# Rescheduling the hidden-layer blocks, transposes and score row around the last two batch chunks of the DLRM tower

A Trainium2 kernel in raw Bass, reviewed for correctness before it was run.

## The reference

~~~python
import numpy as np
import jax
import jax.numpy as jnp
def _softmax(x, axis=-1):
    return jax.nn.softmax(x, axis=axis)
def _gelu(x):
    return jax.nn.gelu(x, approximate=True)
def _silu(x):
    return jax.nn.silu(x)
def _sigmoid(x):
    return jax.nn.sigmoid(x)
def _layernorm(x, axis=-1, eps=1e-05):
    m = jnp.mean(x, axis=axis, keepdims=True)
    v = jnp.var(x, axis=axis, keepdims=True)
    return (x - m) / jnp.sqrt(v + eps)
def _scatter_add(tgt, idx, src, axis=0):
    return tgt.at[idx].add(src)
def _segment_sum(src, seg, n):
    return jax.ops.segment_sum(src, seg, n)
kernel_name = 'mk_dlrm_tower_d1_rec_r8_636a32'
def setup_inputs(seed: int=0):
    np.random.seed(seed)
    _w = jnp.asarray
    def _rec_inputs():
        import jax
        import jax.numpy as jnp
        _tk = jax.random.key(seed)
        dense_ctx = jax.random.normal(jax.random.fold_in(_tk, 190), (512, 16), jnp.float32)
        ids = jnp.stack([jax.random.randint(jax.random.fold_in(_tk, 200 + f), (512,), 0, v, jnp.int32) for f, v in enumerate([1250, 12500, 125000, 1000, 1000, 1250, 1250, 1000, 1000, 1250, 1250, 12500, 1000, 1000, 12500, 12500, 1000, 1250, 1250, 1000, 1000, 1250, 12500, 1250, 12500, 1250, 1000])], axis=1)
        tbl_0 = 0.05 * jax.random.normal(jax.random.fold_in(_tk, 500 + 0), (1250, 128), jnp.float32)
        tbl_1 = 0.05 * jax.random.normal(jax.random.fold_in(_tk, 500 + 1), (12500, 128), jnp.float32)
        tbl_2 = 0.05 * jax.random.normal(jax.random.fold_in(_tk, 500 + 2), (125000, 128), jnp.float32)
        tbl_3 = 0.05 * jax.random.normal(jax.random.fold_in(_tk, 500 + 3), (1000, 128), jnp.float32)
        tbl_4 = 0.05 * jax.random.normal(jax.random.fold_in(_tk, 500 + 4), (1000, 128), jnp.float32)
        tbl_5 = 0.05 * jax.random.normal(jax.random.fold_in(_tk, 500 + 5), (1250, 128), jnp.float32)
        tbl_6 = 0.05 * jax.random.normal(jax.random.fold_in(_tk, 500 + 6), (1250, 128), jnp.float32)
        tbl_7 = 0.05 * jax.random.normal(jax.random.fold_in(_tk, 500 + 7), (1000, 128), jnp.float32)
        tbl_8 = 0.05 * jax.random.normal(jax.random.fold_in(_tk, 500 + 8), (1000, 128), jnp.float32)
        tbl_9 = 0.05 * jax.random.normal(jax.random.fold_in(_tk, 500 + 9), (1250, 128), jnp.float32)
        tbl_10 = 0.05 * jax.random.normal(jax.random.fold_in(_tk, 500 + 10), (1250, 128), jnp.float32)
        tbl_11 = 0.05 * jax.random.normal(jax.random.fold_in(_tk, 500 + 11), (12500, 128), jnp.float32)
        tbl_12 = 0.05 * jax.random.normal(jax.random.fold_in(_tk, 500 + 12), (1000, 128), jnp.float32)
        tbl_13 = 0.05 * jax.random.normal(jax.random.fold_in(_tk, 500 + 13), (1000, 128), jnp.float32)
        tbl_14 = 0.05 * jax.random.normal(jax.random.fold_in(_tk, 500 + 14), (12500, 128), jnp.float32)
        tbl_15 = 0.05 * jax.random.normal(jax.random.fold_in(_tk, 500 + 15), (12500, 128), jnp.float32)
        tbl_16 = 0.05 * jax.random.normal(jax.random.fold_in(_tk, 500 + 16), (1000, 128), jnp.float32)
        tbl_17 = 0.05 * jax.random.normal(jax.random.fold_in(_tk, 500 + 17), (1250, 128), jnp.float32)
        tbl_18 = 0.05 * jax.random.normal(jax.random.fold_in(_tk, 500 + 18), (1250, 128), jnp.float32)
        tbl_19 = 0.05 * jax.random.normal(jax.random.fold_in(_tk, 500 + 19), (1000, 128), jnp.float32)
        tbl_20 = 0.05 * jax.random.normal(jax.random.fold_in(_tk, 500 + 20), (1000, 128), jnp.float32)
        tbl_21 = 0.05 * jax.random.normal(jax.random.fold_in(_tk, 500 + 21), (1250, 128), jnp.float32)
        tbl_22 = 0.05 * jax.random.normal(jax.random.fold_in(_tk, 500 + 22), (12500, 128), jnp.float32)
        tbl_23 = 0.05 * jax.random.normal(jax.random.fold_in(_tk, 500 + 23), (1250, 128), jnp.float32)
        tbl_24 = 0.05 * jax.random.normal(jax.random.fold_in(_tk, 500 + 24), (12500, 128), jnp.float32)
        tbl_25 = 0.05 * jax.random.normal(jax.random.fold_in(_tk, 500 + 25), (1250, 128), jnp.float32)
        tbl_26 = 0.05 * jax.random.normal(jax.random.fold_in(_tk, 500 + 26), (1000, 128), jnp.float32)
        _rk = jax.random.fold_in(_tk, 7)
        W_top1 = 0.0521996 * jax.random.normal(jax.random.fold_in(_tk, 801), (367, 512), jnp.float32)
        W_top2 = 0.0441942 * jax.random.normal(jax.random.fold_in(_tk, 802), (512, 256), jnp.float32)
        W_top3 = 0.0625 * jax.random.normal(jax.random.fold_in(_tk, 803), (256, 1), jnp.float32)
        b_top1 = jnp.zeros((512,), jnp.float32)
        b_top2 = jnp.zeros((256,), jnp.float32)
        return (dense_ctx, ids, tbl_0, tbl_1, tbl_2, tbl_3, tbl_4, tbl_5, tbl_6, tbl_7, tbl_8, tbl_9, tbl_10, tbl_11, tbl_12, tbl_13, tbl_14, tbl_15, tbl_16, tbl_17, tbl_18, tbl_19, tbl_20, tbl_21, tbl_22, tbl_23, tbl_24, tbl_25, tbl_26, W_top1, b_top1, W_top2, b_top2, W_top3)
    dense_ctx, ids, tbl_0, tbl_1, tbl_2, tbl_3, tbl_4, tbl_5, tbl_6, tbl_7, tbl_8, tbl_9, tbl_10, tbl_11, tbl_12, tbl_13, tbl_14, tbl_15, tbl_16, tbl_17, tbl_18, tbl_19, tbl_20, tbl_21, tbl_22, tbl_23, tbl_24, tbl_25, tbl_26, W_top1, b_top1, W_top2, b_top2, W_top3 = _rec_inputs()
    def _L0_rec_setup():
        import jax, jax.numpy as jnp
        import numpy as np
        NUM_FEATURES = 27
        EMBED_DIM = 128
        BATCH = 4096
        key = jax.random.key(seed)
        inputs = jax.random.normal(key, (BATCH, NUM_FEATURES, EMBED_DIM), dtype=jnp.float32)
        return {'inputs': inputs}
    _L0_rec_all = _L0_rec_setup()
    _L0_rec_in = {k: v for k, v in _L0_rec_all.items() if k in ()}
    del _L0_rec_all
    return {'dense_ctx': dense_ctx, 'ids': ids, 'tbl_0': tbl_0, 'tbl_1': tbl_1, 'tbl_2': tbl_2, 'tbl_3': tbl_3, 'tbl_4': tbl_4, 'tbl_5': tbl_5, 'tbl_6': tbl_6, 'tbl_7': tbl_7, 'tbl_8': tbl_8, 'tbl_9': tbl_9, 'tbl_10': tbl_10, 'tbl_11': tbl_11, 'tbl_12': tbl_12, 'tbl_13': tbl_13, 'tbl_14': tbl_14, 'tbl_15': tbl_15, 'tbl_16': tbl_16, 'tbl_17': tbl_17, 'tbl_18': tbl_18, 'tbl_19': tbl_19, 'tbl_20': tbl_20, 'tbl_21': tbl_21, 'tbl_22': tbl_22, 'tbl_23': tbl_23, 'tbl_24': tbl_24, 'tbl_25': tbl_25, 'tbl_26': tbl_26, 'W_top1': W_top1, 'b_top1': b_top1, 'W_top2': W_top2, 'b_top2': b_top2, 'W_top3': W_top3}
def reference(dense_ctx, ids, tbl_0, tbl_1, tbl_2, tbl_3, tbl_4, tbl_5, tbl_6, tbl_7, tbl_8, tbl_9, tbl_10, tbl_11, tbl_12, tbl_13, tbl_14, tbl_15, tbl_16, tbl_17, tbl_18, tbl_19, tbl_20, tbl_21, tbl_22, tbl_23, tbl_24, tbl_25, tbl_26, W_top1, b_top1, W_top2, b_top2, W_top3):
    import jax
    import jax.numpy as jnp
    def _L0_rec_ref(inputs):
        import jax, jax.numpy as jnp
        import numpy as np
        NUM_FEATURES = 27
        EMBED_DIM = 128
        BATCH = 4096
        interactions = jnp.einsum('bnd,bmd->bnm', inputs, inputs)
        n = inputs.shape[1]
        i, j = jnp.triu_indices(n, k=1)
        return interactions[:, i, j]
    e = jnp.stack([tbl_0[ids[:, 0]], tbl_1[ids[:, 1]], tbl_2[ids[:, 2]], tbl_3[ids[:, 3]], tbl_4[ids[:, 4]], tbl_5[ids[:, 5]], tbl_6[ids[:, 6]], tbl_7[ids[:, 7]], tbl_8[ids[:, 8]], tbl_9[ids[:, 9]], tbl_10[ids[:, 10]], tbl_11[ids[:, 11]], tbl_12[ids[:, 12]], tbl_13[ids[:, 13]], tbl_14[ids[:, 14]], tbl_15[ids[:, 15]], tbl_16[ids[:, 16]], tbl_17[ids[:, 17]], tbl_18[ids[:, 18]], tbl_19[ids[:, 19]], tbl_20[ids[:, 20]], tbl_21[ids[:, 21]], tbl_22[ids[:, 22]], tbl_23[ids[:, 23]], tbl_24[ids[:, 24]], tbl_25[ids[:, 25]], tbl_26[ids[:, 26]]], axis=1)
    z = _L0_rec_ref(e)
    z = z.reshape(z.shape[0], -1)
    h = jnp.concatenate([z, dense_ctx], axis=1)
    h = jnp.maximum(h @ W_top1 + b_top1, 0.0)
    h = jnp.maximum(h @ W_top2 + b_top2, 0.0)
    y = h @ W_top3
    return y
_drawn_inputs = setup_inputs
def setup_inputs(seed=0):
    import zlib
    import numpy as np
    out = dict(_drawn_inputs(seed))
    spreads = {'b_top1': (0.0, 0.1), 'b_top2': (0.0, 0.1)}
    factors = {}
    for name, (base, spread) in spreads.items():
        noise = np.random.default_rng([zlib.crc32(name.encode()), seed]).standard_normal(out[name].shape)
        drawn = base * np.exp(spread * noise) if base else spread * noise
        out[name] = jnp.asarray(drawn.astype(out[name].dtype))
    for name, factor in factors.items():
        out[name] = (out[name] * factor).astype(out[name].dtype)
    return out
~~~

## The kernel before

This version passed the check below.

~~~python
from contextlib import ExitStack
import concourse.bass as bass
from concourse import mybir
F32 = mybir.dt.float32
F32R = mybir.dt.float32r
I32 = mybir.dt.int32
U32 = mybir.dt.uint32
ALU = mybir.AluOpType
ACT = mybir.ActivationFunctionType
P = 128
QUAD = 32
QUADS = P // QUAD
BANK = 512
TGROUP = 4
PICK_ROWS = 8
ROWBUFS = 3
WARMUP = 12
TILES = 4
PICKED = (3, 4, 7, 8, 12, 13, 16, 19, 20)
def low_columns(features):
    return features - 1 - QUADS * TILES
def pair_place(lower, upper, features):
    low = low_columns(features)
    if upper > low:
        return (upper - low - 1) % QUADS, lower, (upper - low - 1) // QUADS
    return (upper - 1) // (TILES - 1), moved_row(features) + lower, (upper - 1) % (TILES - 1)
def moved_row(features):
    return features - 1 - QUADS
def slot_order(features):
    return list(PICKED) + [t for t in range(features) if t not in PICKED]
def dlrm_tower(nc, ids, ids_picked, dense, picked, gathered, w1, b1, w2, b2, w3, out):
    K = len(picked)
    F = K + len(gathered)
    CHUNKS = ids.shape[1]
    DROWS, B = dense.shape[1:]
    D = gathered[0].shape[1]
    H1 = w1.shape[2]
    H2 = w2.shape[2]
    OB1, OB2 = H1 // P, H2 // P
    PR = picked[0].shape[0] // PICK_ROWS
    BLOCKS = P // QUADS
    REGION = 2 * (BANK // P)
    REGIONS = BLOCKS // REGION
    assert D == P and B == CHUNKS * P == BANK and F <= QUAD - DROWS and OB1 == 4 and OB2 == 2
    LOW = low_columns(F)
    MOVED = moved_row(F)
    PER_QUADRANT = TILES - 1
    MOVES = -(-LOW // PER_QUADRANT)
    assert 0 < LOW <= QUADS * PER_QUADRANT and MOVED + LOW <= QUAD and CHUNKS == ROWBUFS + 1
    assert w1.shape[1] == TILES
    GROUPS = [(a, min(a + TGROUP, F)) for a in range(K, F, TGROUP)]
    NG = len(GROUPS)
    LASTK = PICK_ROWS - 1
    HALFK = PICK_ROWS // 2
    def low_after(i):
        return HALFK if i > 0 else LASTK
    assert K >= TILES and K >= NG and NG % 2 == 1
    with ExitStack() as ctx:
        def sb(name, shape, dt=F32):
            return ctx.enter_context(nc.sbuf_tensor(name, shape, dt))
        def ps(name, shape):
            return ctx.enter_context(nc.psum_tensor(name, shape, F32))
        def sem(name):
            return ctx.enter_context(nc.semaphore(name))
        idx = sb("idx", [P, CHUNKS, F - K], I32)
        rows = sb("rows", [P, ROWBUFS, F - K, D])
        embT = sb("embT", [P, CHUNKS, BLOCKS, QUADS, QUAD])
        pairs = sb("pairs", [P, TILES, B])
        stage = sb("stage", [LOW, 2, LOW, P])
        ident = sb("ident", [P, P])
        w1_sb = sb("w1_sb", [P, TILES, H1])
        w2_sb = sb("w2_sb", [P, OB1, H2])
        w3_sb = sb("w3_sb", [P, OB2])
        b1_sb = sb("b1_sb", [P, OB1])
        b2_sb = sb("b2_sb", [P, OB2])
        zero = sb("zero", [P, 1])
        h1 = sb("h1", [P, 2, OB1, P])
        h2 = sb("h2", [P, 2, OB2, P])
        y_sb = sb("y_sb", [1, B])
        rownum = sb("rownum", [PR, PICK_ROWS])
        wanted = sb("wanted", [PR, 2, B], I32)
        table = sb("table", [PR, 2, PICK_ROWS, D])
        high = sb("high", [PR, 2, PICK_ROWS, D], F32R)
        low = sb("low", [PR, 2, PICK_ROWS, D], F32R)
        onehot = sb("onehot", [PR, 2, PICK_ROWS, B], F32R)
        last_negated = sb("last_negated", [PR, 1])
        one = sb("one", [PR, 1])
        off = sb("off", [PR, B])
        tp = [ps(f"tp{i}", [P, TGROUP, P]) for i in range(2)]
        gram = [ps(f"gram{i}", [P, REGION, P]) for i in range(2)]
        acc = [ps(f"acc{i}", [P, BANK]) for i in range(2)]
        s_ids = sem("s_ids")
        s_w1 = sem("s_w1")
        s_small = sem("s_small")
        s_dense = sem("s_dense")
        s_y = sem("s_y")
        s_rownum = sem("s_rownum")
        s_table = [sem(f"s_table{i}") for i in range(2)]
        s_wanted = [sem(f"s_wanted{i}") for i in range(2)]
        s_gath = [[sem(f"s_gath{c}_{q}") for q in range(NG)] for c in range(CHUNKS)]
        s_zeroident = sem("s_zeroident")
        s_zero = sem("s_zero")
        s_ident = sem("s_ident")
        s_padded = sem("s_padded")
        s_cleared = sem("s_cleared")
        s_onehot = sem("s_onehot")
        s_lasthot = sem("s_lasthot")
        s_consts = sem("s_consts")
        s_negated = sem("s_negated")
        s_off = sem("s_off")
        s_high = sem("s_high")
        s_low = sem("s_low")
        s_pick = sem("s_pick")
        s_pickout = sem("s_pickout")
        s_tp = sem("s_tp")
        s_emb = [sem(f"s_emb{i}") for i in range(2)]
        s_gram = sem("s_gram")
        s_pairs = [sem(f"s_pairs_{e}") for e in ("dve", "act")]
        s_moved = [sem(f"s_moved{i}") for i in range(2)]
        s_h1 = sem("s_h1")
        s_h1out = [sem(f"s_h1out{i}") for i in range(2)]
        s_h2 = sem("s_h2")
        s_h2out = [sem(f"s_h2out{i}") for i in range(2)]
        s_yacc = sem("s_yacc")
        s_yout = sem("s_yout")
        def h1_bank(o):
            return acc[o][:, 0:P] if o < 2 else gram[o - 2][:, 0, :]
        def emb_out(copy, n):
            a, b = GROUPS[n % NG]
            return copy(embT[:, n // NG, :, :, a:b].rearrange("d g s t -> d s g t"),
                        tp[n % 2][:, 0:b - a, :].rearrange("d t (s g) -> d s g t", s=QUADS))
        def pairs_out(copy, c, h, quadrants):
            for s in quadrants:
                b0 = s * BLOCKS + h * REGION
                rows_of = gram[h % 2][QUAD * s:QUAD * s + F]
                for j in range(QUADS):
                    at = s * (F - 1) + LOW + j
                    copy(pairs[QUAD * j:QUAD * j + F, :, c * P + b0:c * P + b0 + REGION],
                         rows_of[:, :, at:at + QUADS * (TILES - 1) + 1:QUADS].rearrange("p g r -> p r g"))
                last = copy(stage[:, c % 2, :, b0:b0 + REGION],
                            rows_of[0:LOW, :, s * (F - 1):s * (F - 1) + LOW].rearrange("p g r -> p r g"))
            return last
        H1_LAST = (2, 3, 0, 1)
        def h1_order(c):
            if c == CHUNKS - 2:
                return (early_block, *range(early_block))
            return h2_order(c)
        def h2_order(c):
            return H1_LAST if c == CHUNKS - 1 else tuple(range(OB1))
        def moved_count(c):
            return 16 * MOVES * (c // 2 + 1)
        def h1_done(c, o):
            return c * OB1 + h1_order(c).index(o) + 1
        def h1_left(c, o):
            return 2 * c + h1_order(c).index(o) // 2 + 1
        def h2_bank(c, o):
            return h1_bank(h2_order(c)[o])
        def y_bank(c):
            return acc[0][0:1, 0:P] if c < CHUNKS - 2 else tp[c % 2][0:1, 0, :]
        def groups_after(c, o):
            if c == 0:
                return range(NG + 2 + o, min(NG + 3 + o, 2 * NG))
            if c + 1 == CHUNKS:
                return []
            if c + 2 == CHUNKS and o == OB1 - 1:
                return []
            after = [range(0, 2), range(2, 3), range(3, 4), range(4, NG)][o]
            return [NG * (c + 1) + q for q in after]
        late_group = CHUNKS * NG - 1
        early_block = OB1 - 1
        assert NG == 5 and 2 * NG - (NG + 2) <= REGIONS
        block = ctx.enter_context(nc.Block())
        @block.sync
        def _(sp):
            def load_picked(i):
                if i >= 2:
                    sp.wait_ge(s_onehot, (i - 1) * LASTK)
                    sp.wait_ge(s_lasthot, i - 1)
                sp.dma_start(wanted[:, i % 2, :],
                             ids_picked[i:i + 1, :].to_broadcast([PR, B])).then_inc(s_wanted[i % 2], 16)
                if i >= 2:
                    sp.wait_ge(s_low, i - 1)
                rows_of = picked[i].rearrange("(p k) d -> p k d", k=PICK_ROWS)
                cut = PR // 16 * 16
                for a, b in ((0, cut), (cut, PR)):
                    sp.dma_start(table[a:b, i % 2, :, :], rows_of[a:b]).then_inc(s_table[i % 2], 16)
            sp.dma_start(idx[:, :, :], ids).then_inc(s_ids, 16)
            load_picked(0)
            load_picked(1)
            sp.dma_start(w2_sb[:, :, :], w2).then_inc(s_small, 16)
            sp.dma_start(w3_sb[:, :], w3).then_inc(s_small, 16)
            sp.dma_start(b1_sb[:, :], b1).then_inc(s_small, 16)
            sp.dma_start(b2_sb[:, :], b2).then_inc(s_small, 16)
            for i in range(2, K):
                load_picked(i)
            sp.dma_start(w1_sb[:, :, :], w1).then_inc(s_w1, 16)
            sp.wait_ge(s_cleared, TILES)
            for j in range(QUADS):
                top = QUAD * (j + 1)
                sp.dma_start(pairs[top - DROWS:top, TILES - 1, :], dense[j]).then_inc(s_dense, 16)
            def store_y(c):
                sp.wait_ge(s_yout, c + 1)
                sp.dma_start(out[c], y_sb[0:1, c * P:(c + 1) * P]).then_inc(s_y, 16)
            for c in range(CHUNKS):
                for e in range(2):
                    sp.wait_ge(s_pairs[e], REGIONS * (c + 1))
                for j in range(MOVES):
                    u0, u1 = PER_QUADRANT * j, min(PER_QUADRANT * (j + 1), LOW)
                    sp.dma_start(pairs[QUAD * j + MOVED:QUAD * j + MOVED + u1, 0:u1 - u0, c * P:(c + 1) * P],
                                 stage[0:u1, c % 2, u0:u1, :]).then_inc(s_moved[c % 2], 16)
                if c > 0:
                    store_y(c - 1)
            store_y(CHUNKS - 1)
            sp.wait_ge(s_y, 16 * CHUNKS)
        @block.gpsimd
        def _(pool):
            nc.gpsimd.iota(rownum[:, :], base=0, pattern=[[1, PICK_ROWS]], channel_multiplier=PICK_ROWS,
                           allow_small_or_imprecise_dtypes=True).then_inc(s_rownum, 1)
            nc.gpsimd.iota(last_negated[:, :], base=-LASTK, pattern=[[0, 1]], channel_multiplier=-PICK_ROWS,
                           allow_small_or_imprecise_dtypes=True).then_inc(s_negated, 1)
            nc.gpsimd.memset(ident[:, :], 0.0).then_inc(s_zeroident, 1)
            pool.wait_ge(s_zeroident, 1)
            nc.gpsimd.affine_select(out=ident[:, :], in_=ident[:, :], compare_op=ALU.not_equal, fill=1.0,
                                    base=0, pattern=[[-1, P]], channel_multiplier=1).then_inc(s_ident, 1)
            pool.wait_ge(s_ids, 16)
            for c in range(CHUNKS):
                if c == ROWBUFS:
                    pool.wait_ge(s_tp, NG)
                for q, (a, b) in enumerate(GROUPS):
                    for t in range(a - K, b - K):
                        pool.indirect_dma_start(
                            rows[:, c % ROWBUFS, t, :], None, gathered[t],
                            bass.IndirectOffsetOnAxis(ap=idx[:, c, t:t + 1].bitcast(U32), axis=0),
                        ).then_inc(s_gath[c][q], 16)
        @block.tensor
        def _(pe):
            def pick(i):
                pe.wait_ge(s_high, i + 1)
                if i >= 2:
                    pe.wait_ge(s_pickout, i - 1)
                for k in range(HALFK):
                    pe.wait_ge(s_onehot, i * LASTK + k + 1)
                    nc.tensor.matmul(acc[i % 2][:, :], high[:, i % 2, k, :], onehot[:, i % 2, k, :],
                                     start=(k == 0), stop=False)
                pe.wait_ge(s_low, i + 1)
                for k in range(HALFK):
                    nc.tensor.matmul(acc[i % 2][:, :], low[:, i % 2, k, :], onehot[:, i % 2, k, :],
                                     start=False, stop=False)
                for k in (LASTK, *range(HALFK, LASTK)):
                    if k == LASTK:
                        pe.wait_ge(s_lasthot, i + 1)
                    else:
                        pe.wait_ge(s_onehot, i * LASTK + k + 1)
                    for part in (high, low):
                        last = nc.tensor.matmul(acc[i % 2][:, :], part[:, i % 2, k, :], onehot[:, i % 2, k, :],
                                                start=False, stop=(k == LASTK - 1 and part is low))
                last.then_inc(s_pick, 1)
            def transposes(n):
                c, q = n // NG, n % NG
                a, b = GROUPS[q]
                pe.wait_ge(s_gath[c][q], 16 * (b - a))
                if n >= 2:
                    pe.wait_ge(s_emb[n % 2], n // 2)
                for t in range(a, b):
                    last = nc.tensor.transpose(tp[n % 2][:, t - a, :], rows[:, c % ROWBUFS, t - K, :], ident[:, :])
                last.then_inc(s_tp, 1)
            def gram_region(c, h):
                n = c * REGIONS + h
                if h < 2 and c >= 2:
                    before = c - 1 if (c, 2 + h) == (CHUNKS - 1, early_block) else c - 2
                    pe.wait_ge(s_h1out[h], h1_left(before, 2 + h))
                if n >= 2:
                    for e in range(2):
                        pe.wait_ge(s_pairs[e], n - 1)
                for i in range(REGION):
                    four = embT[:, c, h * REGION + i, :, :]
                    last = nc.tensor.matmul(
                        gram[h % 2][:, i, 0:QUADS * (F - 1)].rearrange("p (s n) -> p s n", s=QUADS),
                        four.rearrange("d s n -> d (s n)"), four[:, :, 1:F], start=True, stop=True)
                last.then_inc(s_gram, 1)
            def layer1(c, o, tiles=range(TILES)):
                if tiles[0] == 0 and c < CHUNKS - 1 or tiles[0] == TILES - 1:
                    first = tiles[0]
                else:
                    first = None
                for r in tiles:
                    last = nc.tensor.matmul(h1_bank(o), w1_sb[:, r, o * P:(o + 1) * P],
                                            pairs[:, r, c * P:(c + 1) * P], start=(r == first),
                                            stop=(r == tiles[-1] and tiles[0] == 0))
                if tiles[0] == 0:
                    last.then_inc(s_h1, 1)
            def layer2(c):
                order = h2_order(c)
                for i in order:
                    pe.wait_ge(s_h1out[i % 2], h1_left(c, i))
                    for o in range(OB2):
                        if i == order[0] and o == 1:
                            pe.wait_ge(s_h1out[1], h1_left(c, order[1]))
                        last = nc.tensor.matmul(h2_bank(c, o), w2_sb[:, i, o * P:(o + 1) * P],
                                                h1[:, c % 2, i, :], start=(i == order[0]), stop=(i == order[-1]))
                        if i == order[-1]:
                            last.then_inc(s_h2, 1)
            def layer3(c):
                for i in range(OB2):
                    pe.wait_ge(s_h2out[i], c + 1)
                    last = nc.tensor.matmul(y_bank(c), w3_sb[:, i:i + 1], h2[:, c % 2, i, :],
                                            start=(i == 0), stop=(i == OB2 - 1))
                last.then_inc(s_yacc, 1)
            pe.wait_ge(s_ident, 1)
            for _ in range(WARMUP):
                nc.tensor.matmul(acc[1][:, 0:P], ident[:, :], ident[:, :], start=True, stop=True)
            for i in range(K):
                pick(i)
                if i < NG:
                    transposes(i)
            transposes(NG)
            transposes(NG + 1)
            pe.wait_ge(s_padded, 1)
            pe.wait_ge(s_pickout, K)
            for c in range(CHUNKS):
                for bank in range(2):
                    pe.wait_ge(s_emb[bank], (NG * (c + 1) + 1 - bank) // 2)
                for h in range(REGIONS):
                    gram_region(c, h)
                    if h == 0 and c >= 2:
                        layer3(c - 2)
                    if c == 0:
                        for n in groups_after(c, h):
                            transposes(n)
                if c == 0:
                    continue
                if c == 1:
                    pe.wait_ge(s_w1, 16)
                    pe.wait_ge(s_small, 64)
                    pe.wait_ge(s_dense, 16 * QUADS)
                pe.wait_ge(s_moved[(c - 1) % 2], moved_count(c - 1))
                for o in h1_order(c - 1):
                    if c == CHUNKS - 1 and o == early_block:
                        continue
                    if o == 0 and c >= 2:
                        pe.wait_ge(s_yout, c - 1)
                    if o >= 2:
                        for e in range(2):
                            pe.wait_ge(s_pairs[e], REGIONS * c + o + 1)
                    layer1(c - 1, o)
                    for n in groups_after(c, o):
                        transposes(n)
                layer2(c - 1)
                if c == CHUNKS - 2:
                    transposes(late_group)
                    pe.wait_ge(s_moved[c % 2], moved_count(c))
                    layer1(c, early_block)
            c = CHUNKS - 1
            for o in H1_LAST:
                if o < 2:
                    pe.wait_ge(s_h2out[o], c)
                layer1(c, o, [TILES - 1])
            layer3(c - 1)
            pe.wait_ge(s_moved[c % 2], moved_count(c))
            for o in H1_LAST:
                layer1(c, o, range(TILES - 1))
            layer2(c)
            layer3(c)
        @block.vector
        def _(dve):
            def transposed(n):
                if n == NG or (n % 2 == 0 and n > NG):
                    dve.wait_ge(s_tp, n + 1)
                    emb_out(nc.vector.tensor_copy, n).then_inc(s_emb[n % 2], 1)
            def h1_block(c, o):
                dve.wait_ge(s_h1, h1_done(c, o))
                nc.vector.tensor_scalar(h1[:, c % 2, o, :], h1_bank(o), b1_sb[:, o:o + 1], 0.0,
                                        ALU.add, ALU.max).then_inc(s_h1out[0], 1)
            def h2_block(c):
                dve.wait_ge(s_h2, c * OB2 + 1)
                nc.vector.tensor_scalar(h2[:, c % 2, 0, :], h2_bank(c, 0), b2_sb[:, 0:1], 0.0,
                                        ALU.add, ALU.max).then_inc(s_h2out[0], 1)
            def y_row(c):
                dve.wait_ge(s_yacc, c + 1)
                nc.vector.tensor_copy(y_sb[0:1, c * P:(c + 1) * P], y_bank(c)).then_inc(s_yout, 1)
            nc.vector.memset(zero[:, :], 0.0).then_inc(s_zero, 1)
            nc.vector.memset(one[:, :], 1.0).then_inc(s_consts, 1)
            dve.wait_ge(s_rownum, 1)
            for i in range(K):
                dve.wait_ge(s_wanted[i % 2], 16 * (i // 2 + 1))
                if i >= 2:
                    dve.wait_ge(s_pick, i - 1)
                for k in range(LASTK):
                    nc.vector.tensor_scalar(onehot[:, i % 2, k, :], wanted[:, i % 2, :], rownum[:, k:k + 1],
                                            None, ALU.is_equal).then_inc(s_onehot, 1)
                    if k + 1 == low_after(i):
                        dve.wait_ge(s_high, i + 1)
                        nc.vector.tensor_tensor(low[:, i % 2], table[:, i % 2], high[:, i % 2].bitcast(F32),
                                                ALU.subtract).then_inc(s_low, 1)
            transposed(NG)
            transposed(NG + 1)
            dve.wait_ge(s_cleared, TILES)
            dve.wait_ge(s_small, 64)
            for c in range(CHUNKS):
                if c >= 2:
                    h2_block(c - 2)
                    dve.wait_ge(s_moved[c % 2], moved_count(c - 2))
                for h in range(REGIONS):
                    dve.wait_ge(s_gram, c * REGIONS + h + 1)
                    pairs_out(nc.vector.tensor_copy, c, h, (0, 1)).then_inc(s_pairs[0], 1)
                    if h == 0 and c >= 2:
                        y_row(c - 2)
                    if c == 0:
                        for n in groups_after(c, h):
                            transposed(n)
                for o in h1_order(c - 1) if c > 0 else []:
                    if o % 2 == 0:
                        h1_block(c - 1, o)
                    for n in groups_after(c, o):
                        transposed(n)
                if c == CHUNKS - 2:
                    transposed(late_group)
            c = CHUNKS - 1
            h2_block(c - 1)
            y_row(c - 1)
            h1_block(c, 2)
            h1_block(c, 0)
            h2_block(c)
            y_row(c)
        @block.scalar
        def _(act):
            def transposed(n):
                if n < NG or (n % 2 == 1 and n > NG):
                    act.wait_ge(s_tp, n + 1)
                    emb_out(nc.scalar.copy, n).then_inc(s_emb[n % 2], 1)
            def h1_block(c, o):
                act.wait_ge(s_h1, h1_done(c, o))
                nc.scalar.activation(h1[:, c % 2, o, :], h1_bank(o), ACT.Relu,
                                     bias=b1_sb[:, o:o + 1]).then_inc(s_h1out[1], 1)
            def h2_block(c):
                act.wait_ge(s_h2, c * OB2 + 2)
                nc.scalar.activation(h2[:, c % 2, 1, :], h2_bank(c, 1), ACT.Relu,
                                     bias=b2_sb[:, 1:2]).then_inc(s_h2out[1], 1)
            def split(i):
                act.wait_ge(s_table[i % 2], 32 * (i // 2 + 1))
                if i >= 2:
                    act.wait_ge(s_pick, i - 1)
                nc.scalar.copy(high[:, i % 2], table[:, i % 2]).then_inc(s_high, 1)
            def last_onehot(i):
                act.wait_ge(s_wanted[i % 2], 16 * (i // 2 + 1))
                if i >= 1:
                    act.wait_ge(s_lasthot, i)
                if i >= 2:
                    act.wait_ge(s_pick, i - 1)
                nc.scalar.activation(off[:, :], wanted[:, i % 2, :], ACT.Abs,
                                     bias=last_negated[:, :]).then_inc(s_off, 1)
                act.wait_ge(s_off, i + 1)
                nc.scalar.activation(onehot[:, i % 2, LASTK, :], off[:, :], ACT.Relu,
                                     bias=one[:, :], scale=-1.0).then_inc(s_lasthot, 1)
            act.wait_ge(s_zero, 1)
            pads = embT[:, :, :, :, F:QUAD].rearrange("d c g s n -> d (c g s) n")
            nc.scalar.copy(pads, zero[:, :].unsqueeze(2).to_broadcast(list(pads.shape))).then_inc(s_padded, 1)
            act.wait_ge(s_negated, 1)
            act.wait_ge(s_consts, 1)
            split(0)
            last_onehot(0)
            split(1)
            last_onehot(1)
            for i in range(K):
                if i < TILES:
                    nc.scalar.copy(pairs[:, i, :], zero[:, :].to_broadcast([P, B])).then_inc(s_cleared, 1)
                act.wait_ge(s_pick, i + 1)
                if i + 2 < K:
                    split(i + 2)
                nc.scalar.copy(embT[:, :, :, :, i].rearrange("d c g s -> d c s g"),
                               acc[i % 2][:, :].rearrange("d (c s g) -> d c s g", c=CHUNKS, s=QUADS),
                               ).then_inc(s_pickout, 1)
                if i + 2 < K:
                    last_onehot(i + 2)
                if i < NG:
                    transposed(i)
            act.wait_ge(s_cleared, TILES)
            act.wait_ge(s_small, 64)
            for c in range(CHUNKS):
                if c >= 2:
                    h2_block(c - 2)
                    act.wait_ge(s_moved[c % 2], moved_count(c - 2))
                for h in range(REGIONS):
                    act.wait_ge(s_gram, c * REGIONS + h + 1)
                    pairs_out(nc.scalar.copy, c, h, (2, 3)).then_inc(s_pairs[1], 1)
                    if c == 0:
                        for n in groups_after(c, h):
                            transposed(n)
                for o in h1_order(c - 1) if c > 0 else []:
                    if o % 2 == 1 and (c, o) != (CHUNKS - 1, early_block):
                        h1_block(c - 1, o)
                    for n in groups_after(c, o):
                        transposed(n)
                if c == CHUNKS - 2:
                    transposed(late_group)
                    h1_block(c, early_block)
            c = CHUNKS - 1
            h2_block(c - 1)
            h1_block(c, 3)
            h1_block(c, 1)
            h2_block(c)
def kernel(**inputs):
    import numpy as np
    import concourse.bacc as bacc
    from concourse.bass_utils import run_bass_kernel_spmd
    ids, dense, w1 = inputs["ids"], inputs["dense_ctx"], inputs["W_top1"]
    B, F = ids.shape
    h1 = w1.shape[1]
    drows = dense.shape[1] // QUADS
    order = slot_order(F)
    slot_of = {t: n for n, t in enumerate(order)}
    placed = np.zeros((QUADS, QUAD, TILES, h1), w1.dtype)
    pair = 0
    for t in range(F):
        for u in range(t + 1, F):
            lower, upper = sorted((slot_of[t], slot_of[u]))
            placed[pair_place(lower, upper, F)] = w1[pair]
            pair += 1
    placed[:, QUAD - drows:, TILES - 1] = w1[pair:].reshape(QUADS, drows, h1)
    K = len(PICKED)
    laid = {
        "ids": ids[:, order[K:]].reshape(B // P, P, F - K).transpose(1, 0, 2),
        "ids_picked": ids[:, order[:K]].T,
        "dense": dense.T.reshape(QUADS, drows, B),
        "w1": placed.reshape(P, TILES, h1),
        "b1": inputs["b_top1"].reshape(-1, P).T,
        "w2": inputs["W_top2"].reshape(h1 // P, P, -1).transpose(1, 0, 2),
        "b2": inputs["b_top2"].reshape(-1, P).T,
        "w3": inputs["W_top3"].reshape(-1, P).T,
    }
    for t in range(F):
        laid[f"tbl_{t}"] = inputs[f"tbl_{t}"]
    nc = bacc.Bacc("TRN2", target_bir_lowering=False, num_devices=1)
    arrays, ap = {}, {}
    for name, a in laid.items():
        a = np.ascontiguousarray(a)
        arrays[f"in_{name}_dram"] = a
        ap[name] = nc.dram_tensor(f"in_{name}_dram", a.shape, mybir.dt.from_np(a.dtype), kind="ExternalInput").ap()
    out = nc.dram_tensor("out_y_dram", (B // P, 1, P), F32, kind="ExternalOutput").ap()
    tables = [ap[f"tbl_{t}"] for t in order]
    dlrm_tower(nc, ap["ids"], ap["ids_picked"], ap["dense"], tables[:K], tables[K:],
               ap["w1"], ap["b1"], ap["w2"], ap["b2"], ap["w3"], out)
    r = run_bass_kernel_spmd(nc, [arrays], core_ids=[0])
    return r.results[0]["out_y_dram"].reshape(B, 1)
~~~

## The change

The change takes more work off the tail of the kernel. While chunk 3's Gram matrices are still ahead, the TensorE now finishes three of chunk 2's four first-layer blocks (3, 2, 1) instead of one. It also runs chunk 1's third layer there and interleaves the last two transpose groups with those blocks. VectorE and ScalarE evacuate in the same new order, and an explicit wait on chunk 3's pair copies is placed ahead of the last chunk's first layer.

~~~diff
--- before.py
+++ after.py
@@ -142,9 +142,9 @@
             return last
         H1_LAST = (2, 3, 0, 1)
         def h1_order(c):
             if c == CHUNKS - 2:
-                return (early_block, *range(early_block))
+                return EARLY + tuple(o for o in range(OB1) if o not in EARLY)
             return h2_order(c)
         def h2_order(c):
             return H1_LAST if c == CHUNKS - 1 else tuple(range(OB1))
         def moved_count(c):
@@ -161,15 +161,15 @@
             if c == 0:
                 return range(NG + 2 + o, min(NG + 3 + o, 2 * NG))
             if c + 1 == CHUNKS:
                 return []
-            if c + 2 == CHUNKS and o == OB1 - 1:
-                return []
             after = [range(0, 2), range(2, 3), range(3, 4), range(4, NG)][o]
+            if c + 2 == CHUNKS:
+                after = [range(0, 1), range(1, 2), range(2, 3), range(0)][o]
             return [NG * (c + 1) + q for q in after]
-        late_group = CHUNKS * NG - 1
-        early_block = OB1 - 1
-        assert NG == 5 and 2 * NG - (NG + 2) <= REGIONS
+        EARLY = (3, 2, 1)
+        LATE = (None, CHUNKS * NG - 2, CHUNKS * NG - 1)
+        assert NG == 5 and NG - 2 <= REGIONS
         block = ctx.enter_context(nc.Block())
         @block.sync
         def _(sp):
             def load_picked(i):
@@ -266,9 +266,9 @@
                 last.then_inc(s_tp, 1)
             def gram_region(c, h):
                 n = c * REGIONS + h
                 if h < 2 and c >= 2:
-                    before = c - 1 if (c, 2 + h) == (CHUNKS - 1, early_block) else c - 2
+                    before = c - 1 if c == CHUNKS - 1 else c - 2
                     pe.wait_ge(s_h1out[h], h1_left(before, 2 + h))
                 if n >= 2:
                     for e in range(2):
                         pe.wait_ge(s_pairs[e], n - 1)
@@ -321,9 +321,9 @@
                 for bank in range(2):
                     pe.wait_ge(s_emb[bank], (NG * (c + 1) + 1 - bank) // 2)
                 for h in range(REGIONS):
                     gram_region(c, h)
-                    if h == 0 and c >= 2:
+                    if h == 0 and 2 <= c < CHUNKS - 1:
                         layer3(c - 2)
                     if c == 0:
                         for n in groups_after(c, h):
                             transposes(n)
@@ -334,9 +334,9 @@
                     pe.wait_ge(s_small, 64)
                     pe.wait_ge(s_dense, 16 * QUADS)
                 pe.wait_ge(s_moved[(c - 1) % 2], moved_count(c - 1))
                 for o in h1_order(c - 1):
-                    if c == CHUNKS - 1 and o == early_block:
+                    if c == CHUNKS - 1 and o in EARLY:
                         continue
                     if o == 0 and c >= 2:
                         pe.wait_ge(s_yout, c - 1)
                     if o >= 2:
@@ -346,12 +346,18 @@
                     for n in groups_after(c, o):
                         transposes(n)
                 layer2(c - 1)
                 if c == CHUNKS - 2:
-                    transposes(late_group)
                     pe.wait_ge(s_moved[c % 2], moved_count(c))
-                    layer1(c, early_block)
+                    for o, n in zip(EARLY, LATE):
+                        layer1(c, o)
+                        if o == EARLY[0]:
+                            layer3(c - 1)
+                        if n is not None:
+                            transposes(n)
             c = CHUNKS - 1
+            for e in range(2):
+                pe.wait_ge(s_pairs[e], REGIONS * CHUNKS)
             for o in H1_LAST:
                 if o < 2:
                     pe.wait_ge(s_h2out[o], c)
                 layer1(c, o, [TILES - 1])
@@ -397,25 +403,33 @@
             dve.wait_ge(s_cleared, TILES)
             dve.wait_ge(s_small, 64)
             for c in range(CHUNKS):
                 if c >= 2:
-                    h2_block(c - 2)
+                    if c < CHUNKS - 1:
+                        h2_block(c - 2)
                     dve.wait_ge(s_moved[c % 2], moved_count(c - 2))
                 for h in range(REGIONS):
                     dve.wait_ge(s_gram, c * REGIONS + h + 1)
                     pairs_out(nc.vector.tensor_copy, c, h, (0, 1)).then_inc(s_pairs[0], 1)
-                    if h == 0 and c >= 2:
+                    if h == 0 and 2 <= c < CHUNKS - 1:
                         y_row(c - 2)
                     if c == 0:
                         for n in groups_after(c, h):
                             transposed(n)
                 for o in h1_order(c - 1) if c > 0 else []:
-                    if o % 2 == 0:
+                    if o % 2 == 0 and not (c == CHUNKS - 1 and o in EARLY):
                         h1_block(c - 1, o)
                     for n in groups_after(c, o):
                         transposed(n)
                 if c == CHUNKS - 2:
-                    transposed(late_group)
+                    h2_block(c - 1)
+                    for o, n in zip(EARLY, LATE):
+                        if o % 2 == 0:
+                            h1_block(c, o)
+                        if o == EARLY[0]:
+                            y_row(c - 1)
+                        if n is not None:
+                            transposed(n)
             c = CHUNKS - 1
             h2_block(c - 1)
             y_row(c - 1)
             h1_block(c, 2)
@@ -477,24 +491,29 @@
             act.wait_ge(s_cleared, TILES)
             act.wait_ge(s_small, 64)
             for c in range(CHUNKS):
                 if c >= 2:
-                    h2_block(c - 2)
+                    if c < CHUNKS - 1:
+                        h2_block(c - 2)
                     act.wait_ge(s_moved[c % 2], moved_count(c - 2))
                 for h in range(REGIONS):
                     act.wait_ge(s_gram, c * REGIONS + h + 1)
                     pairs_out(nc.scalar.copy, c, h, (2, 3)).then_inc(s_pairs[1], 1)
                     if c == 0:
                         for n in groups_after(c, h):
                             transposed(n)
                 for o in h1_order(c - 1) if c > 0 else []:
-                    if o % 2 == 1 and (c, o) != (CHUNKS - 1, early_block):
+                    if o % 2 == 1 and not (c == CHUNKS - 1 and o in EARLY):
                         h1_block(c - 1, o)
                     for n in groups_after(c, o):
                         transposed(n)
                 if c == CHUNKS - 2:
-                    transposed(late_group)
-                    h1_block(c, early_block)
+                    h2_block(c - 1)
+                    for o, n in zip(EARLY, LATE):
+                        if o % 2 == 1:
+                            h1_block(c, o)
+                        if n is not None:
+                            transposed(n)
             c = CHUNKS - 1
             h2_block(c - 1)
             h1_block(c, 3)
             h1_block(c, 1)
~~~

## The check

The check is the build for the chip, then a run in the instruction-level simulator with its race detector on. The run must end, and the outputs must be finite and agree with the reference within bounds. The ways it can end:

A. it passes
B. a data race: two accesses to the same memory (SBUF, PSUM or DRAM) that nothing orders, a PSUM bank conflict among them
C. a semaphore race: a wait that different increments can meet, or an increment or clear that is not ordered with a wait and can change what the wait sees
D. deadlock or hang: instructions wait on each other for ever, whether the build finds the cycle, the simulator stops, or the run times out
E. NaN or inf turns up in an output or on the way
F. wrong values: finite, but they differ from the reference by more than the check allows
G. a read of memory that was never written or still holds another tile's data, or an access out of bounds
H. the build refuses the kernel: no space, an operand or instruction that the hardware rules do not allow, or a check of the builder such as low-precision accumulation
I. the chip stops the program with an error

## The review, before the run

Constants: CHUNKS=4, NG=5, REGIONS=4, OB1=4, MOVES=4. `h1_order(2)` is now (3,2,1,0). `EARLY` is assigned after the helpers but before any engine block calls them, and no use of `early_block` or `late_group` remains.

**First-layer counts.** PE raises `s_h1` for chunk 2 in the order 3,2,1,0, giving 9,10,11,12. `h1_done` returns the same values. ACT evacuates 3 then 1, so `s_h1out[1]` goes 5, 6. DVE evacuates 2 then 0, so `s_h1out[0]` goes 5, 6. `h1_left` gives index//2+1 = 1,1,2,2 above 4, which agrees because parities still alternate.

**gram banks.**
- Early blocks 3 and 2 write `gram[1]` and `gram[0]`. Chunk 2's copies out are complete, since `layer1(1, 3)` waited for `s_pairs` at 12 on both engines.
- Chunk 1's blocks 2 and 3 have left, because `layer2(1)` waited for 4 on both `s_h1out`.
- Before chunk 3 overwrites these banks, `before = c - 1` makes both regions 0 and 1 wait for 5. That is exactly block 2 on DVE and block 3 on ACT.

**acc banks, the place that deserves the least trust.**
- `layer2(1)` leaves h2 in `acc[0]` and `acc[1]`. Early block 1 overwrites `acc[1]`, and `layer1` itself contains no wait.
- `layer3(c - 1)` stands after the first early block, ahead of block 1, and waits for both `s_h2out` at 2. Both h2 reads are therefore complete.
- `layer3(1)` puts y in `acc[0]`. The next writer is `layer1(2, 0)`, behind `pe.wait_ge(s_yout, c - 1)` = 2, which follows `y_row(1)`.
- `layer2(2)` writes `acc[0]` after `s_h1out[0]` = 6 and `acc[1]` after `s_h1out[1]` = 6.

**Tail.** ACT no longer has a chunk 2 block after its chunk 3 copies, so that indirect ordering is gone. The added wait for `s_pairs` at 16 replaces it, covering the reads of `pairs` tile 3 and the writes to both gram tensors. `acc` waits for `s_h2out` at 3. Moved rows land only in tiles 0 to 2, and PE waits for 128 on `s_moved[1]` before reading them. y of chunks 2 and 3 uses `tp`, already drained by the `s_emb` waits of 10.

**Transposes.** PE issues 15, 16, 17, then 18 and 19, so `s_tp` still rises in index order. 17 needs `s_emb[1]` at 8 (15, ACT). 18 needs `s_emb[0]` at 9 (16, DVE). 19 needs `s_emb[1]` at 9 (17, ACT). Each of those copies comes earlier in its engine's program.

**Deadlock.**
- End of trip 2 on PE: layer1(2,3), layer3(1), layer1(2,2), T18, layer1(2,1), T19.
- DVE: h2(1), y(1), h1(2,2), copy 18. ACT: h2(1), h1(2,3), h1(2,1), copy 19. Neither waits for something PE issues only after needing that engine.
- SP passes `store_y(0)` once `y_row(0)` runs in trip 2, then issues chunk 2's moves before it blocks on `store_y(1)`. PE's wait of 128 on `s_moved[0]` is therefore met.

**y sequence.** layer3 runs for 0 in trip 2, for 1 at its end, then for 2 and 3 in the tail. `y_row` follows that order, once per chunk, and so does `h2_block` on both engines.

**SBUF reuse.** Chunk 2's early h1 goes to slot 0, last read by `layer2(0)`, which precedes `s_h1` = 9 on PE. `h2` slot 1 is rewritten only after `layer3(1)`. `stage` keeps its `s_moved` guards of 64.

**Accumulation.** Each early block is four consecutive matmuls with `start` on tile 0. The split groups of chunk 3 see no other start in their banks; `layer3(2)` goes to `tp[0]`. As the Trainium skill's PSUM page states, a start clears the written bits of a whole bank on each quadrant its output touches, so this separation is what matters.

**Numerics and layout.** Weights, placement and summation order inside each block are unchanged.

Chances: A 93%, B 2.5%, C 1%, D 1.5%, E 0.3%, F 1%, G 0.3%, H 0.3%, I 0.1%.

Forecast: A

## The result

The version passed the check.

## An earlier try

An earlier version of this change failed with a data race:

~~~text
RaceCondition: Single-core race (core 0)
READ(pairs) without proper synchronization with prior op WRITE(pairs) which is Activation instruction #202, but this READ is only synchronized with Activation instructions through #201.
Prior Instruction I-1692 : ACT TensorCopy wait:S[s_gram]>=15 out=[dt.float32@pairs_set+464:[[2048, 27], [512, 4], [1, 8]]] in=[dt.float32@gram0_set+65598:[[1024, 27], [4, 4], [128, 8]]] 
Current Instruction I-1019 :  PE Matmult out=[dt.float32@gram0_set:[[1024, 128], [1, 128]]] in=[dt.float32@pairs_set+1920:[[2048, 128], [1, 128]], dt.float32@w1_sb_set+1792:[[2048, 128], [1, 128]]] start_tensor_calc=True stop_tensor_calc=False tile_size=(128, 128) tile_position=(0, 0) 
~~~

From that version to this one:

~~~diff
--- before.py
+++ after.py
@@ -355,6 +355,8 @@
                         if n is not None:
                             transposes(n)
             c = CHUNKS - 1
+            for e in range(2):
+                pe.wait_ge(s_pairs[e], REGIONS * CHUNKS)
             for o in H1_LAST:
                 if o < 2:
                     pe.wait_ge(s_h2out[o], c)
~~~

## Why

The earlier try decides the riskiest place. It differs from this version only by the two lines `for e in range(2): pe.wait_ge(s_pairs[e], REGIONS * CHUNKS)`, and it failed with a race on `pairs`.

**What raced.**
- The reported read is at `pairs_set+1920`. A `pairs` row is 4·512 elements and 1920 = 3·512 + 384, so this is tile 3 of chunk 3. `w1_sb_set+1792` = 3·512 + 256 is tile 3, block 2. The reader is the first matmul of the tail, `layer1(3, 2, [3])`.
- The writer waits for `S[s_gram]>=15` = 3·4 + 2 + 1, which is chunk 3, region 2. Its output offset 464 = 384 + 2·32 + 2·8 gives quadrant 2, the first of ACT's two.
- PE's newest knowledge of ACT's copies came from `gram_region(3, 3)`, which waits for `s_pairs` at n − 1 = 14, the end of region 1. That fits "only synchronized with Activation instructions through #201", with #202 the first copy of region 2.

**Why the change opened it.** In the version before, ACT evacuated chunk 2's block 1 in trip 3, after its chunk 3 copies. `layer2(2)` waited for that on `s_h1out[1]`, so the copies were ordered by side effect. Trip 3 also waited for `s_pairs` at 15 ahead of block 2. Now blocks 3, 2 and 1 run in trip 2, and ACT's `s_h1out[1]` reaches 6 before any chunk 3 copy.

DVE still evacuates block 0 after its chunk 3 copies, so `layer2(2)`'s wait for `s_h1out[0]` at 6 kept DVE's side ordered. Only ACT's side was left open. `s_h2out[1]` at 3 also follows ACT's copies, but PE first waits for it at o = 1, after the tile 3 reads of blocks 2, 3 and 0.

**Why 16.** The tile 3 reads need all four regions of chunk 3. By the code, the old value 15 would leave ACT's region 3 copies unordered (not run). The same wait orders the tail's writes to both gram tensors after their last copies out.

**acc banks.** `layer2(1)` leaves its second output in `acc[1]`, and early block 1 overwrites it. The order comes from `if o == EARLY[0]: layer3(c - 1)`, because `layer3(1)` waits for both `s_h2out` at 2. With `layer3` moved behind block 1, PE would write `acc[1]` with no wait on ACT's read of it (not run). `layer3(1)` writes y to `acc[0]`, and PE waits for `s_yout` at 2 ahead of `layer1(2, 0)`.

**gram banks.** Early blocks 3 and 2 sit in `gram[1]` and `gram[0]` until evacuated. `before = c - 1 if c == CHUNKS - 1 else c - 2` makes regions 0 and 1 of chunk 3 wait for 5 on `s_h1out[0]` and `s_h1out[1]`. The trip's opening waits for `s_emb` at 10 and 10 order the same thing: copy 18 follows DVE's block 2, and copy 19 follows ACT's blocks 3 and 1.

**Counts.** `h1_order(2)` = (3, 2, 1, 0) is used by PE, by `h1_done` (9 to 12) and by `h1_left` (5, 5, 6, 6). Odd and even blocks alternate, so `index // 2 + 1` stays right for both engines. Transposes go 15, 16, 17, 18, 19 on PE, and the copies follow on alternating engines.

**End of the run.** SP passes `store_y(0)` once DVE writes y of chunk 0 in trip 2. It then issues chunk 2's moves before it waits for y of chunk 1, so PE's wait for 128 on `s_moved[0]` ends.

**Not settled.** Apart from the two-line wait, no run leaves out a guard, so which of the others are needed rests on the code. The failing run reports only `pairs`; whether the gram write would have been flagged too is not shown. Nothing shows whether the change is faster.

## On a chip

No run on a chip is shown. The Trainium skill's "PSUM — Partial Sum Buffer" page says two engines on one bank and quadrant at once raise an error and can return wrong data. By the code, the simultaneous VectorE and ScalarE reads of a gram tensor stay in different quadrants, but real engine timing and the float32r picks remain untested there.

## The review in hindsight

The review forecast A and was right. The deciding step is in its Tail paragraph: "ACT no longer has a chunk 2 block after its chunk 3 copies, so that indirect ordering is gone. The added wait for `s_pairs` at 16 replaces it". That is the ordering whose absence made the earlier try fail, found from the code alone, with the right engine and the right count.

It ranked the places differently from the evidence. It called the `acc` banks "the place that deserves the least trust", and its argument there holds, but the one fault the runs show was in the tail. It did not spell out why DVE stayed covered, namely that block 0 is still evacuated after DVE's chunk 3 copies.

One slip of wording: it says "`layer1(1, 3)` waited for `s_pairs` at 12", yet the wait stands in the loop before the call, under `if o >= 2:`. Its own point on the `acc` banks says `layer1` contains no wait. It also credited `before = c - 1` without noting that the `s_emb` waits of 10 order the same accesses.

## What to carry to other kernels

When work is moved earlier on one engine, list what its old completion semaphore also proved about instructions ahead of it on that engine. A consumer that relied on that side effect needs another wait that proves the same thing. Check each producer engine separately, since here one engine's ordering survived and the other's vanished. Set the count from the last write the reader needs, not from the last wait that happens to exist.
